# A change to a kernel

A Trainium2 kernel in raw Bass. Each change is traced through the code before it is run; then its result is given, and at the end why.

## The inputs

The reference program's inputs, by name, type and shape:

~~~text
x: float32 [16, 128, 512]
ctx_2048: float32 [16, 128, 512]
L0_attn_gamma: float32 [512]
L0_attn_Wq: float32 [512, 2048]
L0_attn_Wkv: float32 [512, 256]
L0_attn_Wo: float32 [2048, 512]
L0_xattn_w_in: float32 [384, 128]
L0_xattn_b_in: float32 [384]
L0_xattn_w_out: float32 [128, 128]
L0_xattn_b_out: float32 [128]
L0_xattn_w_ct: float32 [128, 128]
L0_xattn_b_ct: float32 [128]
L0_ffn_gate_w: float32 [2816, 512]
L0_ffn_down_w: float32 [512, 1408]
L0_ffn_gate_norm_w: float32 [512]
L0_ffn_down_norm_w: float32 [1408]
~~~

## The kernel

This version passes the check below. Parts that the changes do not touch are left out, as marked.

~~~python
import numpy as np
from contextlib import ExitStack
import concourse.bass as bass
from concourse import mybir
F32 = mybir.dt.float32
F32R = mybir.dt.float32r
BF16 = mybir.dt.bfloat16
ALU = mybir.AluOpType
ACT = mybir.ActivationFunctionType
AX = mybir.AxisListType
P = 128
B = 16
D = 512
KD = D // P
# ... lines 15 to 34 left out
    half = t["half"][:, 0:1].to_broadcast([P, B])
# ... lines 36 to 56 left out
            dve.tensor_tensor(t["scale"][:, :], t["r1"][:, :], t["r2"][:, :], ALU.mult).then_inc(dve_done, 1)
            dve.wait_ge(dve_done, 5)
        else:
            dve.tensor_copy(t["scale"][:, :], t["r1"][:, :]).then_inc(dve_done, 1)
            dve.wait_ge(dve_done, 2)
        dve.scalar_tensor_tensor(out=t["shift"][:, :], in0=mean, scalar=-1.0, in1=t["scale"][:, :],
                                 op0=ALU.mult, op1=ALU.mult)
# ... lines 64 to 66 left out
        def sem(name):
            return ctx.enter_context(nc.semaphore(name))
# ... lines 69 to 141 left out
def attention(nc, t):
    STEPS = U * NG
    TK = NG * P
    PAIRS = H // 2
# ... lines 146 to 149 left out
    with ExitStack() as ctx:
        def sb(name, shape, dt):
            return ctx.enter_context(nc.sbuf_tensor(f"a_{name}", shape, dt))
        def sem(name):
            return ctx.enter_context(nc.semaphore(f"a_{name}"))
# ... lines 155 to 178 left out
        rl = sb("rl", [P, 512], F32)
        oN = sb("oN", [P, 2, 512], F32)
        xh_ready = sem("xh_ready")
        q_full, q_free = sem("q_full"), sem("q_free")
# ... lines 183 to 188 left out
        lnl_ready, rl_ready = sem("lnl_ready"), sem("rl_ready")
        oN_ready = sem("oN_ready")
        y_full, x_new = sem("y_full"), sem("x_new")
        block = ctx.enter_context(nc.Block())
        def real(g):
            return not isinstance(g, int) or 0 <= g < G
# ... lines 195 to 235 left out
            def project(out, w_hi, w_lo):
                for k in range(KD):
                    pe.matmul(out, w_hi(k), xTh[:, k, :], start=(k == 0), stop=False)
                    pe.matmul(out, w_hi(k), xTl[:, k, :], start=False, stop=False)
                    mm = pe.matmul(out, w_lo(k), xTh[:, k, :], start=False, stop=(k == KD - 1))
                return mm
# ... lines 242 to 276 left out
            def values(g, par, s):
                cols = slice(s % NG * P, (s % NG + 1) * P)
                pe.wait_ge(pl_ready, done(g, STEPS, s))
                pe.wait_ge(oN_ready, free(g, STEPS, s))
                pe.wait_ge(rl_ready, free(g, STEPS, s))
                pe.matmul(Lb[:, :], t["onesR"][:, :], ph[:, :], start=True, stop=False)
                pe.matmul(Lb[:, :], t["onesR"][:, :], pl[:, :], start=False, stop=True)
                pe.matmul(Ob[:, :], vh[par][:, cols], ph[:, :], start=True, stop=False)
                pe.matmul(Ob[:, :], vh[par][:, cols], pl[:, :], start=False, stop=False)
                pe.matmul(Ob[:, :], vl[par][:, cols], ph[:, :], start=False, stop=True).then_inc(ol_full, 1)
# ... lines 287 to 318 left out
        def _(act):
# ... lines 320 to 322 left out
            def exponentials(g, s):
                act.wait_ge(s_shifted, done(g, STEPS, s, SH0))
                act.wait_ge(ol_full, free(g, STEPS, s))
                act.activation(pr[:, :], Sb[s % 2][:, :], ACT.Exp, scale=DH ** -0.5).then_inc(pr_ready, 1)
                act.wait_ge(pr_ready, done(g, STEPS, s, PR0))
                act.activation(ph[:, :], pr[:, :], ACT.Copy).then_inc(ph_ready, 1)
# ... lines 329 to 337 left out
            def step(g, par, s):
# ... lines 339 to 356 left out
        def _(pool):
# ... lines 358 to 363 left out
            def step(g, par, s):
                pg, ps = before(g, s, 1)
                if real(pg):
                    pool.wait_ge(ph_ready, done(pg, STEPS, ps))
                    pool.tensor_tensor(pl[:, :], pr[:, :], ph[:, :].bitcast(F32), ALU.subtract).then_inc(pl_ready, 1)
                if real(g):
                    pool.wait_ge(negm_ready, done(g, STEPS, s))
                    pool.wait_ge(s_shifted, free(g, STEPS, s))
                    pool.tensor_tensor(
                        Dg[0:32, :].rearrange("p (c i) -> p c i", i=32),
                        t["ident"][0:32, None, 0:32].to_broadcast([32, 16, 32]),
                        negm[:, :, None].to_broadcast([32, 16, 32]), ALU.mult).then_inc(dg_ready, 1)
                if s == STEPS - 2 and real(g + 1):
                    rotated_low(g + 1, 1 - par, 0)
                for pair_g, pair_par, m in pairs_at(g, par, s):
                    rotated_low(pair_g, pair_par, 1 + m)
            groups(pool, step)
        @block.vector
        def _(dve):
# ... lines 383 to 385 left out
            half = P // 2
            def rotate(g, par, r):
                n = KV + r
                width = rot_width(r)
                bank = qbank(par, n)
# ... lines 391 to 408 left out
            def maxima(g, s):
                dve.wait_ge(s_full, done(g, STEPS, s))
                dve.tensor_reduce(rmax[:, :], Sb[s % 2][:, :].rearrange("p (c i) -> p c i", i=32), AX.X, ALU.max,
                                  apply_transpose=True).then_inc(rmax_ready, 1)
                dve.wait_ge(rmax_ready, done(g, STEPS, s))
                for q in range(4):
                    dve.tensor_copy(mparts[:, q, :], rmax[32 * q:32 * q + 32, :]).then_inc(mparts_ready, 1)
                dve.wait_ge(mparts_ready, done(g, 4 * STEPS, 4 * s + 3))
                dve.wait_ge(dg_ready, free(g, STEPS, s))
                dve.tensor_reduce(negm[:, :], mparts[:, :, :].rearrange("p q c -> p c q"), AX.X, ALU.max,
                                  negate=True).then_inc(negm_ready, 1)
            def normalise(g, s):
                dve.wait_ge(rl_ready, done(g, STEPS, s, RL0))
                dve.wait_ge(y_full, free(g, STEPS, s))
                dve.tensor_tensor(oN[:, s % 2, :], Ob[:, :], rl[:, :], ALU.mult).then_inc(oN_ready, 1)
# ... lines 424 to 433 left out
            def step(g, par, s):
# ... lines 435 to 438 left out
                if s == STEPS - 2 and real(g + 1):
                    dve.wait_ge(v_hi, done(g + 1, 1, 0))
                    dve.tensor_tensor(vl[1 - par][:, :], qbank(1 - par, KV)[:, TK:2 * TK], vh[1 - par][:, :].bitcast(F32),
                                      ALU.subtract).then_inc(q_free, 1)
# ... lines 443 to 445 left out
                if s == STEPS - 3 and real(g + 1):
                    for j in range(NG):
                        dve.wait_ge(xT_hi, done(g + 1, NG, j))
                        cols = slice(j * P, (j + 1) * P)
                        dve.tensor_tensor(xTl[:, :, cols], qbank(1 - par, j)[:, :].rearrange("p (k c) -> p k c", k=KD),
                                          xTh[:, :, cols].bitcast(F32), ALU.subtract).then_inc(q_free, 1)
# ... lines 452 to 460 left out
                if s == STEPS - 4 and real(g + 1):
                    for j in range(NG):
                        b = (g + 1) * NG + j
                        row = t["X"][:, bass.ds(b, 1), :].rearrange("p a d -> p (a d)")
                        dve.tensor_scalar(xh[:, j, :], row, t["scale"][:, bass.ds(b, 1)], t["shift"][:, bass.ds(b, 1)],
                                          ALU.mult, ALU.add).then_inc(xh_ready, 1)
            groups(dve, step)
XH = 8
XD = P // XH
BAND = 64
TS = 64
NT = D // TS
PAIRS = XH // 2
WIN = 3 * TS
SLOTS = 8
Q_PARTS = (0, 1, 2, 0, 1, 0)
K_PARTS = (0, 0, 0, 1, 1, 2)
ROWS = len(Q_PARTS) * XD
SHIFTED = ROWS + 3
Q_RUNS = ((0, 0, 3), (3, 0, 2), (5, 0, 1))
K_RUNS = ((0, 0, 1), (1, 0, 1), (2, 0, 2), (4, 1, 2))
# ... lines 482 to 487 stand in the diff
        folded = ctx.enter_context(nc.semaphore("folded"))
        norm_gpsimd, norm_vector = norm_scales(nc, t, False, ctx)
        bv_out = ctx.enter_context(nc.psum_tensor("bv_out", [P, 512], F32))
        block = ctx.enter_context(nc.Block())
        band = ctx.enter_context(nc.sbuf_tensor("band_f32", [P, 3 * 4 * TS], F32))
        band_in = ctx.enter_context(nc.semaphore("band_in"))
        names = ("wqk", "bqk", "wv", "bv", "wout", "bout", "wct", "bct")
        @block.scalar
        def _(act):
            act.dma_start(band[:, :], dram["band"]).then_inc(band_in, 16)
            act.wait_ge(band_in, 16)
            act.activation(t["band"][:, :], band[:, :], ACT.Copy)
# ... lines 500 to 513 stand in the diff
        @block.vector
# ... lines 515 to 522 stand in the diff
def real(b):
    return not isinstance(b, int) or 0 <= b < B
def cross(nc, t, dram):
    with ExitStack() as ctx:
        def sb(name, shape, dt):
            return ctx.enter_context(nc.sbuf_tensor(f"x_{name}", shape, dt))
        def sem(name):
            return ctx.enter_context(nc.semaphore(f"x_{name}"))
        Sm = ctx.enter_context(nc.psum_tensor("Sm", [P, 2, 512], F32))
        Se = ctx.enter_context(nc.psum_tensor("Se", [P, 2, 512], F32))
# ... lines 533 to 588 stand in the diff
                p, hf = divmod(s, 2)
                for j in range(2):
                    first = 4 * hf + 2 * j
                    kind = {0: 0, NT - 2: 2}.get(first, 1)
                    masks = t["band"][:, kind * 4 * TS:(kind + 1) * 4 * TS].rearrange("p (a r c) -> p a r c", a=2, r=2)
                    for hh in range(2):
                        at = S[TS * hh:TS * hh + TS, j, 0:2 * WIN].rearrange("p (a w c) -> p a w c", a=2, w=3)[:, :, 0:3:2, :]
                        pe.matmul(at, t["ident_b"][:, TS * hh:TS * hh + TS], masks, start=True, stop=True, skip_group_check=True)
                for j in range(2):
                    for a in range(2):
                        tile = 4 * hf + 2 * j + a
# ... lines 600 to 729 stand in the diff
                            act.wait_ge(t["gate_sized"], s)
# ... lines 731 to 822 stand in the diff
                half = p // 2
# ... lines 824 to 882 stand in the diff
MAGIC = 1.5 * 2.0 ** 23
def setup_ffn(nc, t, dram):
    with ExitStack() as ctx:
        def sem(name):
            return ctx.enter_context(nc.semaphore(name))
        WIDTHS = (KD * 2 * F, KF * D)
# ... lines 889 to 905 left out
        def _(sp):
            sp.dma_start(w[1][:, :].rearrange("p (k n) -> p k n", k=KF), dram["downT"].rearrange("(k p) n -> p k n", p=P)).then_inc(down_in, 16)
            sp.wait_ge(down_in, 16)
        @block.gpsimd
        def _(pool):
            norm_gpsimd(pool)
            pool.dma_start(t["g1"][:, :], dram["g1"].rearrange("(a n) -> a n", a=1).to_broadcast([P, D])).then_inc(rows_in, 16)
            pool.dma_start(t["g2"][:, :], dram["g2"].rearrange("(a n) -> a n", a=1).to_broadcast([P, F])).then_inc(rows_in, 16)
            pool.wait_ge(rows_in, 32)
        @block.tensor
        def _(pe):
            for i in range(2):
                pe.wait_ge(sized, i + 1)
                pe.matmul(total[:, i:i + 1], t["ones"][:, :], size[:, i:i + 1], start=True, stop=True).then_inc(summed, 1)
        @block.scalar
        def _(act):
            def take_offset(n):
                i, a = PIECES[n]
                act.wait_ge(rounded, n + 1)
                act.activation(q[i][:, a:a + PIECE], w[i][:, a:a + PIECE], ACT.Copy, bias=-MAGIC).then_inc(whole, 1)
# ... lines 926 to 932 left out
        def _(dve):
            def factors(i):
                dve.wait_ge(summed, i + 1)
                dve.tensor_scalar(mean[:, i:i + 1], total[:, i:i + 1], 1.0 / (P * WIDTHS[i]), EPS, ALU.mult, ALU.max).then_inc(chain, 1)
# ... lines 937 to 973 left out
def ffn(nc, t, out):
    H0 = 2
    with ExitStack() as ctx:
        def sb(name, shape, dt):
            return ctx.enter_context(nc.sbuf_tensor(f"f_{name}", shape, dt))
        def sem(name):
            return ctx.enter_context(nc.semaphore(f"f_{name}"))
# ... lines 981 to 1026 left out
        def _(pe):
            def gate_up(b, par, c):
                lo, hi = CHUNKS[c]
                i = (par + c) % 2
                pe.wait_ge(h_ready, free(b, NC, c))
                for bank, at in ((Gb[i], 0), (Ub[i], F)):
                    for k in range(KD):
                        w = k * 2 * F + at
                        mm = pe.matmul(bank[:, 0:hi - lo], xqT[par][:, k * P:(k + 1) * P], t["gateQ"][:, w + lo:w + hi],
                                       start=(k == 0), stop=(k == KD - 1))
                mm.then_inc(gu_full, 1)
            def step(b, par):
# ... lines 1039 to 1042 left out
                if real(b - 1):
# ... lines 1044 to 1046 left out
                    for k in range(KF):
                        mm = pe.transpose(T2[:, k * P:(k + 1) * P], hq[:, k * P:(k + 1) * P], t["ident_b"][:, :])
# ... lines 1049 to 1116 left out
                    pool.tensor_tensor(rms[:, :], hms[:, :], t["half"][:, :], ALU.pow).then_inc(rms_ready, 1)
# ... lines 1118 to 1135 left out
        def _(dve):
            dve.sem_inc(h_ready, H0)
            def row(name, b):
                return t[name][:, bass.ds(b, 1), :].rearrange("p a d -> p (a d)")
# ... lines 1140 to 1142 left out
                dve.tensor_scalar(xn[:, :], row("X", b), t["scale"][:, bass.ds(b, 1)], t["shift"][:, bass.ds(b, 1)],
                                  ALU.mult, ALU.add).then_inc(xn_ready, 1)
# ... lines 1145 to 1167 left out
            def hidden(b, par, c):
                lo, hi = CHUNKS[c]
# ... lines 1170 to 1179 left out
            def hidden_maximum(b, c):
                lo, hi = CHUNKS[c]
# ... lines 1182 to 1208 left out
            def step(b, par):
# ... lines 1210 to 1237 left out
def program(nc, dram, out):
    with ExitStack() as ctx:
        def sb(name, shape, dt):
            return ctx.enter_context(nc.sbuf_tensor(name, shape, dt))
        t = {
            "X": sb("X", [P, B, D], F32),
            "ident": sb("ident", [P, P], F32), "ident_b": sb("ident_b", [P, P], BF16),
            "ones": sb("ones", [P, P], F32), "onesR": sb("onesR", [P, P], F32R),
            "half": sb("half", [P, 1], F32), "Dg": sb("Dg", [P, 512], F32R),
# ... lines 1247 to 1252 left out
        with ExitStack() as own:
            def sa(name, shape, dt):
                t[name] = own.enter_context(nc.sbuf_tensor(name, shape, dt))
# ... lines 1256 to 1269 left out
        t["gate_in"] = gate_stack.enter_context(nc.semaphore("gate_in"))
        t["gate_sized"] = gate_stack.enter_context(nc.semaphore("gate_sized"))
        with ExitStack() as own:
            def sa(name, shape, dt):
                t[name] = own.enter_context(nc.sbuf_tensor(name, shape, dt))
            sa("band", [P, 3 * 4 * TS], BF16)
# ... lines 1276 to 1291 stand in the diff
            def sa(name, shape, dt):
                t[name] = own.enter_context(nc.sbuf_tensor(name, shape, dt))
            sa("gateQ", [P, KD * 2 * F], BF16)
            sa("downQ", [P, KF * D], BF16)
            sa("g1", [P, D], F32)
            sa("g2", [P, F], F32)
# ... lines 1298 to 1300 left out
def constants():
# ... lines 1302 to 1305 left out
    row, col = np.arange(P)[:, None] % TS, np.arange(TS)[None, :]
    below, above = np.where(col >= row, 0.0, -BIG), np.where(col <= row, 0.0, -BIG)
    none = np.full((P, TS), -BIG)
    return {
        "band": np.concatenate([none, above, below, above, below, above, below, above, below, above, below, none], axis=1).astype(np.float32),
        "ident": np.eye(P, dtype=np.float32),
        "cos": np.concatenate([cos, cos]).astype(np.float32),
        "sinS": np.concatenate([sin, -sin]).astype(np.float32),
        "causal": np.where(key > query, -BIG, 0.0).astype(np.float32),
    }
def cross_layout(w_in, b_in, w_out, b_out, w_ct, b_ct):
    cols = (np.arange(XD)[:, None] + np.arange(XH)[None, :] * XD).reshape(-1)
# ... lines 1318 to 1327 stand in the diff
def kernel(**inputs):
    import concourse.bacc as _bacc
    from concourse.bass_utils import run_bass_kernel_spmd as _run
    nc = _bacc.Bacc("TRN2", target_bir_lowering=False, num_devices=1)
    arrays = {f"in_{name}": np.ascontiguousarray(inputs[key]) for name, key in INS.items()}
    laid_out = cross_layout(*[inputs["L0_xattn_" + name] for name in ("w_in", "b_in", "w_out", "b_out", "w_ct", "b_ct")])
    laid_out |= {"gateT": np.asarray(inputs["L0_ffn_gate_w"]).T, "downT": np.asarray(inputs["L0_ffn_down_w"]).T}
    arrays |= {f"in_{name}": np.ascontiguousarray(a) for name, a in (constants() | laid_out).items()}
    dram = {name[3:]: nc.dram_tensor(name, a.shape, mybir.dt.from_np(a.dtype), kind="ExternalInput").ap()
# ... lines 1337 to 1341 left out
~~~

## The check

Each version is built for the chip and then run in the instruction-level simulator with its race detector on. The run must end, and the outputs must be finite and agree with the reference within bounds. A version can fail by a data race, a semaphore race, a deadlock, NaN or inf, wrong values, a read of memory that it has not written, or a refusal by the build. The simulator fills memory that was never written with NaN and refuses most reads of bytes that still belong to an earlier tile.

## Change 1, to the kernel above

~~~diff
--- before.py
+++ after.py
@@ -482,6 +482,8 @@
 GATE_PIECES = 8
 def window(tile):
     return max(0, (tile - 1) * TS), min(D, (tile + 2) * TS)
+def slot_of(p, hh):
+    return p // 2 * 4 + hh * 2 + p % 2
 def setup_cross(nc, t, dram):
     with ExitStack() as ctx:
         w_in = ctx.enter_context(nc.semaphore("w_in"))
@@ -500,14 +502,17 @@
         @block.sync
         def _(sp):
             for name in names:
-                sp.dma_start(t[name][:, :], dram[name]).then_inc(w_in, 16)
+                dst = t[name][:, :, :] if name == "wout" else t[name][:, :]
+                sp.dma_start(dst, dram[name]).then_inc(w_in, 16)
             sp.wait_ge(w_in, 16 * len(names))
             sp.dma_start(t["gate_f32"][:, :].rearrange("p (k n) -> p k n", k=KD),
                          dram["gateT"].rearrange("(k p) n -> p k n", p=P)).then_inc(t["gate_in"], 16)
         @block.tensor
         def _(pe):
             pe.wait_ge(w_in, 16 * len(names))
-            pe.matmul(bv_out[:, 0:1], t["wout"][:, :], t["bv"][:, :], start=True, stop=True).then_inc(folded, 1)
+            for hh in range(2):
+                mm = pe.matmul(bv_out[:, 0:1], t["wout"][:, hh, :], t["bv"][:, hh:hh + 1], start=(hh == 0), stop=(hh == 1))
+            mm.then_inc(folded, 1)
         @block.gpsimd
         def _(pool):
             norm_gpsimd(pool)
@@ -515,8 +520,9 @@
         def _(dve):
             norm_vector(dve, (lambda: dve.memset(t["Vw"][1][:, :, :], 1.0),))
             dve.memset(t["Vw"][0][:, :, :], 1.0)
-            for i in range(2):
-                dve.memset(t["K"][i][ROWS:SHIFTED, :, :], 1.0)
+            dve.memset(t["mx"][:, :, :], 0.0)
+            for k in t["K"]:
+                dve.memset(k[ROWS:SHIFTED, :, :], 1.0)
             dve.wait_ge(w_in, 16 * len(names))
             dve.wait_ge(folded, 1)
             dve.tensor_tensor(t["bo"][:, :], bv_out[:, 0:1], t["bout"][:, :], ALU.add)
@@ -533,56 +539,39 @@
         XY = ctx.enter_context(nc.psum_tensor("XY", [P, 2, 512], F32))
         Ab = ctx.enter_context(nc.psum_tensor("Ab", [P, 512], F32))
         Bb = ctx.enter_context(nc.psum_tensor("Bb", [P, 512], F32))
-        x1 = [sb(f"x1{i}", [P, D], F32) for i in range(2)]
-        Q, K, Vw = t["Q"], t["K"], t["Vw"]
+        x1 = [sb(f"x1{i}", [P, D], F32) for i in range(3)]
+        Q, K, Vw, mx = t["Q"], t["K"], t["Vw"], t["mx"]
         qp, kp = sb("qp", [P, 3, D], BF16), sb("kp", [P, 3, D], BF16)
         qr, kr = sb("qr", [P, D], F32), sb("kr", [P, D], F32)
-        mx = sb("mx", [P, 2, 16], F32)
-        mr = [sb(f"mr{i}", [16, P], F32) for i in range(2)]
-        m3 = [sb(f"m3{i}", [16, 3, P], BF16) for i in range(2)]
-        ex = [sb(f"ex{i}", [P, PAIRS, NT * WIN], F32) for i in range(2)]
-        oU = sb("oU", [P, 2, D], F32)
-        oN = sb("oN", [P, D], F32)
-        rl = sb("rl", [P, D], F32)
+        mr = [sb(f"mr{i}", [32, TS], F32) for i in range(2)]
+        m3 = [sb(f"m3{i}", [32, 3, TS], BF16) for i in range(2)]
+        ex = sb("ex", [P, PAIRS, NT * WIN], F32)
+        oU, rl = sb("oU", [P, 2, D], F32), sb("rl", [P, 2, D], F32)
         gate = sb("gate", [P, D], F32)
         ctxb = sb("ctxb", [P, D], F32)
         parts = {"q": nc.dram_tensor("q_parts", (3, P, D), BF16, kind="Internal").ap(),
                  "k": nc.dram_tensor("k_parts", (3, P, D), BF16, kind="Internal").ap()}
         x1_ready = sem("x1_ready")
         q_full, k_full, v_full, t_full = sem("q_full"), sem("k_full"), sem("v_full"), sem("t_full")
-        out_full, wct_full, pv_begun, pv_full = sem("out_full"), sem("wct_full"), sem("pv_begun"), sem("pv_full")
+        out_full, wct_full, pv_full = sem("out_full"), sem("wct_full"), sem("pv_full")
         q_high, q_rest, q_mid, q_low = sem("q_high"), sem("q_rest"), sem("q_mid"), sem("q_low")
         k_high, k_rest, k_mid, k_low = sem("k_high"), sem("k_rest"), sem("k_mid"), sem("k_low")
-        q_kept, k_kept = sem("q_kept"), sem("k_kept")
-        parts_free, rows_free = sem("parts_free"), sem("rows_free")
-        qk_in = [sem(f"qk_in{i}") for i in range(2)]
+        q_kept, k_kept, q_in, k_in = sem("q_kept"), sem("k_kept"), sem("q_in"), sem("k_in")
         m_high, m_rest, m_mid, m_low = sem("m_high"), sem("m_rest"), sem("m_mid"), sem("m_low")
         m_in = [sem(f"m_in{i}") for i in range(2)]
         sm_full, mx_ready, se_full, ex_ready = sem("sm_full"), sem("mx_ready"), sem("se_full"), sem("ex_ready")
-        v_ready, o_ready, o_in = sem("v_ready"), sem("o_ready"), sem("o_in")
+        v_ready, o_ready, sums_ready = sem("v_ready"), sem("o_ready"), sem("sums_ready")
         ln_ready, rl_ready, oN_ready = sem("ln_ready"), sem("rl_ready"), sem("oN_ready")
         gate_ready, ctx_in, y_ready, x_new = sem("gate_ready"), sem("ctx_in"), sem("y_ready"), sem("x_new")
         block = ctx.enter_context(nc.Block())
-        QK_IN = 16 * (len(Q_RUNS) + len(K_RUNS))
-        M_IN = 16 * 6
-        O_IN = 16 * 4
-        def wait(eng, signal, count, most=None):
-            if isinstance(count, int):
-                if most is not None:
-                    count = min(count, most)
-                if count <= 0:
-                    return
-            eng.wait_ge(signal, count)
-        def steps(eng, step):
-            for b in range(-2, 3):
-                step(b, b % 2)
-            with eng.Fori(0, 5) as i:
-                step(i * 2 + 3, 1)
-                step(i * 2 + 4, 0)
-            for b in range(B - 3, B + 2):
-                step(b, b % 2)
-        def row(name, b):
-            return t[name][:, bass.ds(b, 1), :].rearrange("p a d -> p (a d)")
+        Q_IN, K_IN = 16 * len(Q_RUNS), 16 * len(K_RUNS)
+        M_IN = 16 * 3
+        def wait(eng, signal, count):
+            if count > 0:
+                eng.wait_ge(signal, count)
+        def steps(step):
+            for b in range(-3, B + 2):
+                step(b)
         @block.tensor
         def _(pe):
             def unit(S, rows, s, still, moving):
@@ -600,130 +589,134 @@
                         lo, hi = window(tile)
                         col = a * WIN + lo - (tile - 1) * TS
                         for hh in range(2):
-                            h = p + 4 * hh
+                            h = slot_of(p, hh)
                             mm = pe.matmul(S[TS * hh:TS * hh + TS, j, col:col + hi - lo],
                                            still[0:rows, h, tile * TS:(tile + 1) * TS], moving[0:rows, h, lo:hi],
                                            start=False, stop=True, skip_group_check=True)
                 return mm
-            def maximum_scores(b, par, s):
-                if s % 4 == 0:
-                    wait(pe, qk_in[s // 4], QK_IN * (b + 1))
+            def maximum_scores(b, s):
+                if s == 0:
+                    wait(pe, q_in, Q_IN * (b + 1))
+                    wait(pe, k_in, K_IN * (b + 1))
                 wait(pe, mx_ready, SLOTS * b + s)
-                unit(Sm, ROWS, s, Q[par], K[par]).then_inc(sm_full, 1)
-            def shifted_scores(b, par, s):
+                unit(Sm, ROWS, s, Q[b % 3], K[b % 3]).then_inc(sm_full, 1)
+            def shifted_scores(b, s):
                 if s % 4 == 0:
                     wait(pe, m_in[s // 4], M_IN * (b + 1))
                 wait(pe, ex_ready, SLOTS * b + s)
-                unit(Se, SHIFTED, s, K[par], Q[par]).then_inc(se_full, 1)
+                unit(Se, SHIFTED, s, K[b % 3], Q[b % 3]).then_inc(se_full, 1)
             def maxima_turned(b, half):
                 wait(pe, mx_ready, SLOTS * b + 4 * half + 4)
-                pe.transpose(Bb[0:16, 0:P], mx[:, half, :], t["ident"][:, :]).then_inc(t_full, 1)
-            def project(bank, b, par, at):
+                pe.matmul(Bb[0:32, 0:TS], mx[:, half, 16:48], t["ident"][:, 0:TS], start=True, stop=False)
+                pe.matmul(Bb[0:32, 0:TS], mx[:, half, 0:32], t["ident"][:, TS:P], start=False, stop=True).then_inc(t_full, 1)
+            def project(b, at):
                 wait(pe, x1_ready, b + 1)
-                return pe.matmul(bank[:, :], t["wqk"][:, at:at + P], x1[par][:, :], start=True, stop=True)
-            def values(b, par):
+                return pe.matmul(Ab[:, :], t["wqk"][:, at:at + P], x1[b % 3][:, :], start=True, stop=True)
+            def values(b):
                 wait(pe, ex_ready, SLOTS * (b + 1))
                 wait(pe, v_ready, b + 1)
                 wait(pe, o_ready, b)
-                pe.sem_inc(pv_begun, 1)
                 for tile in range(NT):
                     lo, hi = window(tile)
                     at = tile * WIN + lo - (tile - 1) * TS
                     for p in range(PAIRS):
                         for hh in range(2):
-                            mm = pe.matmul(XY[32 * p:32 * p + 32, hh, lo:hi], Vw[par][TS * hh:TS * hh + TS, tile, 32 * p:32 * p + 32],
-                                           ex[par][TS * hh:TS * hh + TS, p, at:at + hi - lo],
+                            mm = pe.matmul(XY[32 * p:32 * p + 32, hh, lo:hi], Vw[b % 2][TS * hh:TS * hh + TS, tile, 32 * p:32 * p + 32],
+                                           ex[TS * hh:TS * hh + TS, p, at:at + hi - lo],
                                            start=(tile == 0), stop=True, skip_group_check=True)
                 mm.then_inc(pv_full, 1)
-            def step(b, par):
+            def step(b):
                 for s in range(SLOTS):
                     if real(b + 1):
-                        maximum_scores(b + 1, 1 - par, s)
-                    if real(b):
-                        shifted_scores(b, par, s)
+                        maximum_scores(b + 1, s)
                     if s == 0:
                         if real(b):
                             wait(pe, gate_ready, b - 1)
                             maxima_turned(b, 1)
-                        if real(b + 2):
-                            wait(pe, v_ready, b + 1)
-                            project(Ab, b + 2, par, 0).then_inc(q_full, 1)
-                    if s == 1 and real(b + 2):
-                        wait(pe, m_rest, 2 * (b + 1))
-                        project(Bb, b + 2, par, P).then_inc(k_full, 1)
-                    if s == 2 and real(b - 1):
-                        values(b - 1, 1 - par)
+                        if real(b + 1):
+                            wait(pe, k_rest, min(b + 3, B))
+                            for c in range(KD):
+                                mm = pe.matmul(Ab[:, c * P:(c + 1) * P], x1[(b + 1) % 3][:, c * P:(c + 1) * P], t["wv"][:, :],
+                                               start=True, stop=True)
+                            mm.then_inc(v_full, 1)
+                        if real(b - 1):
+                            values(b - 1)
+                    if real(b):
+                        shifted_scores(b, s)
                     if s == 3 and real(b - 2):
-                        wait(pe, q_rest, b + 3, B)
+                        wait(pe, v_ready, min(b + 2, B))
+                        wait(pe, y_ready, b - 1)
                         wait(pe, x_new, b - 2)
-                        wait(pe, y_ready, b - 1)
                         pe.matmul(Ab[:, :], t["wct"][:, :], gate[:, :], start=True, stop=True).then_inc(wct_full, 1)
                     if s == 4 and real(b + 1):
-                        wait(pe, k_rest, b + 3, B)
+                        wait(pe, m_rest, 2 * (b + 1))
                         maxima_turned(b + 1, 0)
-                    if s == 5 and real(b + 1):
-                        wait(pe, q_rest, b + 3, B)
+                    if s == 5 and real(b + 3):
+                        wait(pe, v_ready, b + 2)
                         wait(pe, x_new, b - 1)
-                        for c in range(KD):
-                            mm = pe.matmul(Ab[:, c * P:(c + 1) * P], x1[1 - par][:, c * P:(c + 1) * P], t["wv"][:, :],
-                                           start=True, stop=True)
-                        mm.then_inc(v_full, 1)
-                    if s == 7 and real(b - 1):
-                        wait(pe, m_rest, 2 * (b + 1) + 1, 2 * B)
+                        project(b + 3, 0).then_inc(q_full, 1)
+                    if s == 6 and real(b - 1):
+                        wait(pe, m_rest, min(2 * (b + 1) + 1, 2 * B))
                         wait(pe, oN_ready, b)
-                        pe.matmul(Bb[:, :], t["wout"][:, :], oN[:, :], start=True, stop=True).then_inc(out_full, 1)
-            steps(pe, step)
+                        for hh in range(2):
+                            mm = pe.matmul(Bb[:, :], t["wout"][:, hh, :], oU[:, hh, :], start=(hh == 0), stop=(hh == 1))
+                        mm.then_inc(out_full, 1)
+                    if s == 7 and real(b + 3):
+                        wait(pe, q_rest, b + 4)
+                        project(b + 3, P).then_inc(k_full, 1)
+            steps(step)
         @block.scalar
         def _(act):
             act.preload_act_table_set("natural_log_exp_and_others")
-            def exponentials(b, par, s):
+            def exponentials(b, s):
                 p, hf = divmod(s, 2)
                 wait(act, se_full, SLOTS * b + s + 1)
                 if s == 0:
-                    wait(act, pv_full, b - 1)
-                act.activation(ex[par][:, p, 4 * hf * WIN:4 * (hf + 1) * WIN].rearrange("p (j c) -> p j c", j=2),
+                    wait(act, pv_full, b)
+                act.activation(ex[:, p, 4 * hf * WIN:4 * (hf + 1) * WIN].rearrange("p (j c) -> p j c", j=2),
                                Se[:, :, 0:2 * WIN], ACT.Exp, scale=XD ** -0.5).then_inc(ex_ready, 1)
             def maxima_high(b, half):
                 wait(act, t_full, 2 * b + half + 1)
                 wait(act, m_in[half], M_IN * b)
-                act.activation(m3[half][:, 0, :], Bb[0:16, 0:P], ACT.Copy).then_inc(m_high, 1)
-            def high(bank, dst, bias, b, full, kept, ready):
+                act.activation(m3[half][:, 0, :], Bb[0:32, 0:TS], ACT.Copy).then_inc(m_high, 1)
+            def high(dst, bias, b, full, kept, ready):
                 wait(act, full, b + 1)
                 wait(act, kept, 16 * b)
-                act.activation(dst[:, 0, :], bank[:, :], ACT.Identity, bias=bias).then_inc(ready, 1)
+                act.activation(dst[:, 0, :], Ab[:, :], ACT.Identity, bias=bias).then_inc(ready, 1)
             def middle(dst, rest, b, rest_ready, ready):
                 wait(act, rest_ready, b + 1)
                 act.activation(dst[:, 1, :], rest[:, :], ACT.Copy).then_inc(ready, 1)
-            def step(b, par):
+            def step(b):
                 for s in range(SLOTS):
-                    if s == 0 and real(b - 2):
-                        wait(act, out_full, b - 1)
-                        wait(act, wct_full, b - 2)
-                        act.activation(gate[:, :], Bb[:, :], ACT.Relu, bias=t["bo"][:, 0:1]).then_inc(gate_ready, 1)
-                    if s == 1 and real(b):
-                        maxima_high(b, 1)
-                    if s == 1 and real(b + 2):
-                        high(Ab, qp, t["bqk"][:, 0:1], b + 2, q_full, q_kept, q_high)
-                    if s == 2 and real(b + 2):
-                        high(Bb, kp, t["bqk"][:, 1:2], b + 2, k_full, k_kept, k_high)
-                        middle(qp, qr, b + 2, q_rest, q_mid)
-                    if s == 3:
+                    if s == 0:
+                        if real(b + 2):
+                            high(kp, t["bqk"][:, 1:2], b + 2, k_full, k_kept, k_high)
+                        if real(b):
+                            maxima_high(b, 1)
                         if real(b - 1):
                             wait(act, pv_full, b)
-                            wait(act, o_in, O_IN * (b - 1))
+                            wait(act, out_full, b - 1)
                             act.activation(oU[:, :, :], XY[:, :, :], ACT.Copy).then_inc(o_ready, 1)
-                        if real(b + 2):
-                            middle(kp, kr, b + 2, k_rest, k_mid)
+                    if s == 1 and real(b + 2):
+                        middle(kp, kr, b + 2, k_rest, k_mid)
+                    if s == 3 and real(b - 1):
+                        wait(act, sums_ready, b)
+                        act.activation(rl[:, :, :], rl[:, :, :], ACT.Ln).then_inc(ln_ready, 1)
+                        wait(act, ln_ready, b)
+                        act.activation(rl[:, :, :], rl[:, :, :], ACT.Exp, scale=-1.0).then_inc(rl_ready, 1)
                     if s == 5 and real(b + 1):
                         maxima_high(b + 1, 0)
-                    if s == 6 and real(b - 1):
-                        wait(act, o_in, O_IN * b)
-                        act.activation(rl[:, :], rl[:, :], ACT.Ln).then_inc(ln_ready, 1)
-                        wait(act, ln_ready, b)
-                        act.activation(rl[:, :], rl[:, :], ACT.Exp, scale=-1.0).then_inc(rl_ready, 1)
+                    if s == 6 and real(b + 3):
+                        high(qp, t["bqk"][:, 0:1], b + 3, q_full, q_kept, q_high)
+                    if s == 7 and real(b + 3):
+                        middle(qp, qr, b + 3, q_rest, q_mid)
                     if real(b):
-                        exponentials(b, par, s)
-                    if isinstance(b, int) and b == B - 1:
+                        exponentials(b, s)
+                    if s == 7 and real(b - 1):
+                        wait(act, out_full, b)
+                        wait(act, wct_full, b - 1)
+                        act.activation(gate[:, :], Bb[:, :], ACT.Relu, bias=t["bo"][:, 0:1]).then_inc(gate_ready, 1)
+                    if b == B - 1:
                         if s == 0:
                             act.wait_ge(t["gate_in"], 16)
                         else:
@@ -731,92 +724,78 @@
                         n = KD * 2 * F // GATE_PIECES
                         act.activation(t["junk"][:, :], t["gate_f32"][:, s * n:(s + 1) * n], ACT.Abs,
                                        accum_out=t["gate_part"][:, s:s + 1]).then_inc(t["gate_sized"], 1)
-            steps(act, step)
+            steps(step)
         @block.gpsimd
         def _(pool):
             def maxima_low(b, half):
                 n = 2 * b + half
                 wait(pool, m_rest, n + 1)
-                pool.tensor_tensor(m3[half][:, 1, :], mr[half][:, :], t["ones"][0:16, :], ALU.mult).then_inc(m_mid, 1)
+                pool.tensor_tensor(m3[half][:, 1, :], mr[half][:, :], t["ones"][0:32, 0:TS], ALU.mult).then_inc(m_mid, 1)
                 wait(pool, m_mid, n + 1)
                 pool.tensor_tensor(m3[half][:, 2, :], mr[half][:, :], m3[half][:, 1, :], ALU.subtract).then_inc(m_low, 1)
             def low(dst, rest, b, mid, ready):
                 wait(pool, mid, b + 1)
                 pool.tensor_tensor(dst[:, 2, :], rest[:, :], dst[:, 1, :], ALU.subtract).then_inc(ready, 1)
-            def step(b, par):
-                for s in range(SLOTS):
-                    if s == 0 and real(b - 2):
-                        wait(pool, gate_ready, b - 1)
-                        wait(pool, ctx_in, 16 * (b - 1))
-                        pool.tensor_tensor(gate[:, :], gate[:, :], ctxb[:, :], ALU.mult).then_inc(y_ready, 1)
-                    if s == 1 and real(b):
-                        maxima_low(b, 1)
-                    if s == 2 and real(b + 2):
-                        low(qp, qr, b + 2, q_mid, q_low)
-                    if s == 3 and real(b + 2):
-                        low(kp, kr, b + 2, k_mid, k_low)
-                    if s == 5 and real(b + 1):
-                        maxima_low(b + 1, 0)
-                    if s == 6 and real(b - 1):
-                        wait(pool, rl_ready, b)
-                        pool.tensor_tensor(oN[:, :], oN[:, :], rl[:, :], ALU.mult).then_inc(oN_ready, 1)
-            steps(pool, step)
+            def step(b):
+                if real(b + 2):
+                    low(qp, qr, b + 2, q_mid, q_low)
+                if real(b):
+                    maxima_low(b, 1)
+                if real(b - 2):
+                    wait(pool, gate_ready, b - 1)
+                    wait(pool, ctx_in, 16 * (b - 1))
+                    pool.tensor_tensor(gate[:, :], gate[:, :], ctxb[:, :], ALU.mult).then_inc(y_ready, 1)
+                if real(b + 2):
+                    low(kp, kr, b + 2, k_mid, k_low)
+                if real(b - 1):
+                    wait(pool, rl_ready, b)
+                    pool.tensor_tensor(oU[:, :, :], oU[:, :, :], rl[:, :, :], ALU.mult).then_inc(oN_ready, 1)
+                if real(b + 1):
+                    maxima_low(b + 1, 0)
+            steps(step)
         @block.sync
         def _(sp):
-            def keep(name, src, b, done_sem, kept):
-                for half in range(2):
-                    wait(sp, qk_in[half], QK_IN * b)
-                sp.sem_inc(parts_free, 1)
+            def keep(name, src, b, done_sem, read, runs, kept):
+                wait(sp, read, runs * b)
                 wait(sp, done_sem, b + 1)
                 sp.dma_start(parts[name].rearrange("j p t -> p j t"), src[:, :, :]).then_inc(kept, 16)
-            def spread(b, par, half, last):
-                wait(sp, se_full, last)
-                sp.sem_inc(rows_free, 1)
-                wait(sp, q_kept, 16 * (b + 1))
-                wait(sp, k_kept, 16 * (b + 1))
-                for tiles, name, runs in ((Q, "q", Q_RUNS), (K, "k", K_RUNS)):
-                    for to, first, n in runs:
-                        rows = parts[name][first:first + n].rearrange("j (d g h) t -> (j d) g (h t)", d=XD, g=2)
-                        sp.dma_start(tiles[par][to * XD:(to + n) * XD, :, :].rearrange("r (g h) t -> r g (h t)", g=2)[:, :, half * 2 * D:(half + 1) * 2 * D],
-                                     rows[:, :, half * 2 * D:(half + 1) * 2 * D]).then_inc(qk_in[half], 16)
-            def maxima_rows(b, par, half):
+            def spread(name, tiles, runs, b, kept, landed):
+                wait(sp, kept, 16 * (b + 1))
+                wait(sp, se_full, SLOTS * (b - 2))
+                for to, first, n in runs:
+                    sp.dma_start(tiles[b % 3][to * XD:(to + n) * XD, :, :].rearrange("r h t -> r (h t)"),
+                                 parts[name][first:first + n].rearrange("j (d h) t -> (j d) (h t)", d=XD)).then_inc(landed, 16)
+            def maxima_rows(b, half):
                 wait(sp, m_low, 2 * b + half + 1)
                 for k in range(3):
-                    for hh in range(2):
-                        to = bass.AP(Q[par], (ROWS + k) * XH * D + (half * 2 + 4 * hh) * D, [[XH * D, 1], [TS, 16], [1, TS]])
-                        sp.dma_start(to, m3[half][:, k, TS * hh:TS * hh + TS]).then_inc(m_in[half], 16)
-            def step(b, par):
-                if real(b + 1):
-                    spread(b + 1, 1 - par, 1, SLOTS * b)
+                    to = bass.AP(Q[b % 3], (ROWS + k) * XH * D + half * 4 * D, [[XH * D, 1], [TS, 32], [1, TS]])
+                    sp.dma_start(to, m3[half][:, k, :]).then_inc(m_in[half], 16)
+            def step(b):
+                if real(b + 2):
+                    keep("q", qp, b + 2, q_low, q_in, Q_IN, q_kept)
                 if real(b):
-                    maxima_rows(b, par, 1)
+                    maxima_rows(b, 1)
+                if real(b + 2):
+                    keep("k", kp, b + 2, k_low, k_in, K_IN, k_kept)
                 if real(b - 1):
                     wait(sp, y_ready, b - 1)
-                    sp.dma_start(ctxb[:, :], dram["ctx"][bass.ds(b - 1, 1), :, :].rearrange("a t d -> t (a d)")).then_inc(ctx_in, 16)
+                    sp.dma_start(ctxb[:, :], dram["ctx"][b - 1]).then_inc(ctx_in, 16)
                 if real(b + 2):
-                    keep("q", qp, b + 2, q_low, q_kept)
-                    keep("k", kp, b + 2, k_low, k_kept)
-                if real(b - 1):
-                    wait(sp, o_ready, b)
-                    wait(sp, out_full, b - 1)
-                    for hh in range(2):
-                        sp.dma_start(oN[TS * hh:TS * hh + TS, :], oU[0:P:2, hh, :]).then_inc(o_in, 16)
-                        sp.dma_start(rl[TS * hh:TS * hh + TS, :], oU[1:P:2, hh, :]).then_inc(o_in, 16)
+                    spread("q", Q, Q_RUNS, b + 2, q_kept, q_in)
+                    spread("k", K, K_RUNS, b + 2, k_kept, k_in)
                 if real(b + 1):
-                    maxima_rows(b + 1, 1 - par, 0)
-                if real(b + 2):
-                    spread(b + 2, par, 0, SLOTS * b + 4)
-            steps(sp, step)
+                    maxima_rows(b + 1, 0)
+            steps(step)
         @block.vector
         def _(dve):
-            def normalised(b, par):
-                wait(dve, v_full, b - 1)
-                dve.tensor_scalar(x1[par][:, :], row("X", b), t["scale"][:, bass.ds(b, 1)], t["shift"][:, bass.ds(b, 1)],
+            def normalised(b):
+                wait(dve, v_full, b - 2)
+                dve.tensor_scalar(x1[b % 3][:, :], t["X"][:, b, :], t["scale"][:, b:b + 1], t["shift"][:, b:b + 1],
                                   ALU.mult, ALU.add).then_inc(x1_ready, 1)
-            def rest(bank, src, dst, bias, b, high_ready, low_ready, ready):
+            def rest(src, dst, bias, b, high_ready, low_ready, ready):
                 wait(dve, high_ready, b + 1)
                 wait(dve, low_ready, b)
-                dve.scalar_tensor_tensor(out=dst[:, :], in0=bank[:, :], scalar=bias, in1=src[:, 0, :],
+                dve.scalar_tensor_tensor(out=dst[:, :], in0=Ab[:, :], scalar=bias, in1=src[:, 0, :],
                                          op0=ALU.add, op1=ALU.subtract).then_inc(ready, 1)
             def maxima(b, s):
                 p, hf = divmod(s, 2)
@@ -824,59 +803,65 @@
                 wait(dve, sm_full, SLOTS * b + s + 1)
                 if s % 4 == 0:
                     wait(dve, t_full, 2 * b - 1 + half)
-                at = (p % 2) * NT + 4 * hf
+                at = 16 + (p % 2) * NT + 4 * hf
                 dve.tensor_reduce(mx[:, half, at:at + 4].rearrange("p (j a) -> p j a", j=2),
                                   Sm[:, :, 0:2 * WIN].rearrange("p j (a c) -> p j a c", a=2), AX.X, ALU.max,
                                   negate=True).then_inc(mx_ready, 1)
             def maxima_rest(b, half):
                 wait(dve, m_high, 2 * b + half + 1)
                 wait(dve, m_low, 2 * b + half - 1)
-                dve.tensor_tensor(mr[half][:, :], Bb[0:16, 0:P], m3[half][:, 0, :], ALU.subtract).then_inc(m_rest, 1)
-            def head_values(b, par):
+                dve.tensor_tensor(mr[half][:, :], Bb[0:32, 0:TS], m3[half][:, 0, :], ALU.subtract).then_inc(m_rest, 1)
+            def head_values(b):
                 wait(dve, v_full, b + 1)
                 wait(dve, pv_full, b - 1)
                 for hh in range(2):
                     for odd in range(2):
-                        dst = Vw[par][TS * hh:TS * hh + TS, odd:NT:2, 0:P:2]
-                        src = Ab[TS * odd:TS * odd + TS, :].rearrange("p (c n) -> p c n", c=KD)[:, :, hh * TS:(hh + 1) * TS]
+                        dst = Vw[b % 2][TS * hh:TS * hh + TS, odd:NT:2, :].rearrange("p c (q u d) -> p c q u d", q=PAIRS, u=2)[:, :, :, 0, :]
+                        src = Ab[TS * odd:TS * odd + TS, :].rearrange("p (c y q d) -> p c y q d", c=KD, y=2, q=PAIRS)[:, :, hh]
                         ins = dve.tensor_copy(dst, src)
                 ins.then_inc(v_ready, 1)
             def statistics(b):
                 wait(dve, x_new, b + 1)
                 dve.bn_stats(t["stats"][:, b, :], t["X"][:, b, :])
-            def step(b, par):
-                if isinstance(b, int) and b == -2:
-                    normalised(0, 0)
+            def step(b):
+                if b == -3:
+                    normalised(0)
                 for s in range(SLOTS):
-                    if s == 1 and real(b):
-                        maxima_rest(b, 1)
-                    if s == 1 and real(b + 2):
-                        rest(Ab, qp, qr, t["bqk"][:, 0:1], b + 2, q_high, q_low, q_rest)
-                    if s == 2 and real(b + 2):
-                        rest(Bb, kp, kr, t["bqk"][:, 1:2], b + 2, k_high, k_low, k_rest)
+                    if s == 0 and real(b + 2):
+                        rest(kp, kr, t["bqk"][:, 1:2], b + 2, k_high, k_low, k_rest)
+                    if real(b + 1):
+                        maxima(b + 1, s)
+                    if s == 0:
+                        if real(b):
+                            maxima_rest(b, 1)
+                        if real(b + 1):
+                            head_values(b + 1)
+                    if s == 1 and real(b - 1):
+                        wait(dve, o_ready, b)
+                        wait(dve, oN_ready, b - 1)
+                        dve.stream_shuffle(rl[:, :, :].rearrange("p a c -> p (a c)"), oU[:, :, :].rearrange("p a c -> p (a c)"),
+                                           [XD + i % XD for i in range(32)]).then_inc(sums_ready, 1)
+                    if s == 2 and real(b + 4):
+                        normalised(b + 4)
                     if s == 4 and real(b - 2):
                         wait(dve, wct_full, b - 1)
-                        dve.scalar_tensor_tensor(out=row("X", b - 2), in0=Ab[:, :], scalar=t["bct"][:, 0:1], in1=row("X", b - 2),
+                        dve.scalar_tensor_tensor(out=t["X"][:, b - 2, :], in0=Ab[:, :], scalar=t["bct"][:, 0:1], in1=t["X"][:, b - 2, :],
                                                  op0=ALU.add, op1=ALU.add).then_inc(x_new, 1)
                     if s == 5 and real(b + 1):
                         maxima_rest(b + 1, 0)
-                    if s == 6 and real(b + 1):
-                        head_values(b + 1, 1 - par)
                     if s == 6 and real(b + 3):
-                        normalised(b + 3, 1 - par)
-                    if real(b + 1):
-                        maxima(b + 1, s)
-                    if isinstance(b, int) and b >= B - 1 and s % 2 == 1:
+                        rest(qp, qr, t["bqk"][:, 0:1], b + 3, q_high, q_low, q_rest)
+                    if b >= B - 1 and s % 2 == 1:
                         first = (b - B + 1) * 4 + s // 2
                         if b < B + 1 and first < B - 2:
                             for at in (first, first + 8):
                                 if at < B - 2:
                                     statistics(at)
-                if isinstance(b, int) and b == B:
+                if b == B:
                     statistics(B - 2)
-                if isinstance(b, int) and b == B + 1:
+                if b == B + 1:
                     statistics(B - 1)
-            steps(dve, step)
+            steps(step)
 CHUNKS = [(c, min(F, c + 512)) for c in range(0, F, 512)]
 NC = len(CHUNKS)
 assert NC == 3
@@ -1276,16 +1261,17 @@
             sa("wqk", [P, 2 * P], F32)
             sa("bqk", [P, 2], F32)
             sa("wv", [P, P], F32)
-            sa("bv", [P, 1], F32)
-            sa("wout", [P, P], F32)
+            sa("bv", [P, 2], F32)
+            sa("wout", [P, 2, P], F32)
+            sa("mx", [P, 2, 48], F32)
             sa("bout", [P, 1], F32)
             sa("bo", [P, 1], F32)
             sa("wct", [P, P], F32)
             sa("bct", [P, 1], F32)
             sa("junk", [P, KD * 2 * F // GATE_PIECES], F32)
             t["Vw"] = [own.enter_context(nc.sbuf_tensor(f"Vw{i}", [P, NT, P], F32)) for i in range(2)]
-            t["Q"] = [own.enter_context(nc.sbuf_tensor(f"Q{i}", [P, XH, D], BF16)) for i in range(2)]
-            t["K"] = [own.enter_context(nc.sbuf_tensor(f"K{i}", [P, XH, D], BF16)) for i in range(2)]
+            t["Q"] = [own.enter_context(nc.sbuf_tensor(f"Q{i}", [P, XH, D], BF16)) for i in range(3)]
+            t["K"] = [own.enter_context(nc.sbuf_tensor(f"K{i}", [P, XH, D], BF16)) for i in range(3)]
             setup_cross(nc, t, dram)
             cross(nc, t, dram)
         with ExitStack() as own:
@@ -1318,10 +1304,15 @@
     cols = np.concatenate([cols, P + cols])
     w_in, w_out = np.asarray(w_in), np.asarray(w_out)
     b_in, b_out, b_ct = np.asarray(b_in), np.asarray(b_out), np.asarray(b_ct)
+    heads = np.array([[slot_of(p, hh) for p in range(PAIRS)] for hh in range(2)])
+    dims = (heads[:, :, None] * XD + np.arange(XD)).reshape(-1)
+    bv, wout = np.zeros((PAIRS, 2, XD, 2), np.float32), np.zeros((PAIRS, 2, XD, 2, P), np.float32)
+    bv[:, 0] = b_in[2 * P + dims].reshape(2, PAIRS, XD).transpose(1, 2, 0)
+    wout[:, 0] = w_out.T[dims].reshape(2, PAIRS, XD, P).transpose(1, 2, 0, 3)
     return {
         "wqk": w_in[cols].T, "bqk": b_in[cols].reshape(2, P).T,
-        "wv": w_in[2 * P:].T, "bv": b_in[2 * P:].reshape(P, 1),
-        "wout": w_out.T, "bout": b_out.reshape(P, 1), "wct": np.asarray(w_ct), "bct": b_ct.reshape(P, 1),
+        "wv": w_in[2 * P + dims].T, "bv": bv.reshape(P, 2),
+        "wout": wout.reshape(P, 2, P), "bout": b_out.reshape(P, 1), "wct": np.asarray(w_ct), "bct": b_ct.reshape(P, 1),
     }
 INS = {"x": "x", "gamma": "L0_attn_gamma", "Wq": "L0_attn_Wq", "Wkv": "L0_attn_Wkv", "Wo": "L0_attn_Wo",
        "ctx": "ctx_2048", "g1": "L0_ffn_gate_norm_w", "g2": "L0_ffn_down_norm_w"}
~~~

### Trace

1. Diff, in order.
 - `slot_of` is new: head slot = `p//2*4 + hh*2 + p%2`.
 - `setup_cross`: a 3-D `wout` DMA, two accumulating matmuls into `bv_out[:, 0:1]`, a memset of `mx`, ones rows over three `K`.
 - `cross` storage: `x1`, `Q`, `K` triple; `ex` single; `mr`/`m3` 32 rows by 64; `oU`/`rl` are `[P,2,D]`; `oN` is gone; semaphores `q_in`, `k_in`, `sums_ready`; `M_IN` = 48; full unroll over b = -3..17.
 - PE: V, wct, Q and K projections all use bank `Ab`; `Bb` holds turned maxima and the output projection. Q and K of b+3 come at s5 and s7.
 - ACT, Pool, SP, DVE: blocks moved to match; sums broadcast by `stream_shuffle`.
 - `program`: shapes of `bv`, `wout`, `mx`; three `Q` and `K`. `cross_layout`: permuted `wv`, `bv`, `wout`.

2. Space. `Q` and `K` grow by 2 × 8192 B, `x1` by 2048, `rl` by 2048, `wout` by 512, `mx` by 256 net. `ex` loses 4*8*192*4 = 24576 B and `oN` 2048. The total shrinks. PSUM: `Sm` 2, `Se` 2, `XY` 2, `Ab`, `Bb` = 8 banks, as before.

3. Do the head layouts agree? `dims` is ordered (hh, p, d), so `Ab` columns are c*128 + hh*64 + p*16 + d, matching `(c y q d)` with `[:, :, hh]`. The destination `(q u d)` with u = 0 puts values in columns 32q+d and leaves ones in 32q+16..31. `XY[32p+16..]` therefore holds sums. The shuffle list is 16 + i%16, so every row of a group of 32 gets a sum. `wout[:, 0]` and `bv[:, 0]` are (4,16,2,P) and (4,16,2), and rows with u = 1 are zero. These agree.

4. Do the turned maxima land correctly? Maxima occupy columns 16..31 of 48, with the rest zero from `dve.memset(t["mx"][:, :, :], 0.0)`. The stationary `16:48` gives rows 0..15 from partitions 0..63. The stationary `0:32` gives rows 16..31 from partitions 64..127. The second matmul adds onto bits set by the first over the same 32 × 64 region. Row r = hh*16 + (p%2)*8 + tile, and r*64 equals the offset of slot `hh*2+p%2` plus tile*64, so `[TS, 32]` from `half*4*D` is right. Three DMAs give 48 = `M_IN`.

5. `mx` reuse: `maxima(b, s)` at s%4 == 0 waits `t_full` ≥ 2b-1+half. `maxima_turned(b-1, half)` raises it to 2(b-1)+half+1 = 2b-1+half. Closed.

6. Single `ex`: the first exponential of b waits `pv_full` ≥ b, meaning `values(b-1)` is finished. PE issues `values(b-1)` at s0 before `shifted_scores(b, 0)`, and the exponential needs that score. No cycle appears, since `values(b-1)` needs only `ex_ready` ≥ 8b, `v_ready` ≥ b and `o_ready` ≥ b-1, all from earlier steps.

7. `Ab` in a middle trip, b = 5. V(6) waits `k_rest` ≥ 8, the readers of K(7). wct(3) waits `v_ready` ≥ 7. Q(8) waits `v_ready` ≥ 7 and `x_new` ≥ 4. K(8) waits `q_rest` ≥ 9. Every predecessor is drained; `k_rest` also follows ACT's read because `rest` waits `k_high`.

8. `Ab` in the tail. Step 13 has no Q or K (16 is not real), so V(15) at step 14 follows wct(11). Is DVE's read for `x_new` = 12 finished? V(15) itself waits only `k_rest` ≥ 16. Ahead of it, `maximum_scores(15, 0)` waits `mx_ready` ≥ 120, raised by DVE at step 13 s7, behind the s4 read on DVE. The Trainium skill gives VectorE a strict FIFO and states that the next op does not start until the pipe empties. That covers the tail.

9. `Ab` in the first trips. b = -3: at s5 `real(0)` holds, and `project(0, 0)` waits `x1_ready` ≥ 1 and writes Q(0). At s7 it waits `q_rest` ≥ 1, and `project(0, P).then_inc(k_full, 1)` writes K(0) into `Ab`.
 b = -2: `real(b + 1)` is `real(-1)`, false. That skips `maximum_scores` with its `q_in`/`k_in` waits, and the V block with the only `wait(pe, k_rest, min(b + 3, B))`. `real(b)` and `real(b-1)` are false too. The next PE work is s5, `real(1)`: `wait(pe, v_ready, 0)` and `wait(pe, x_new, -3)` issue nothing, because `wait` acts only for count > 0. Then `project(1, 0)` waits `x1_ready` ≥ 2 and overwrites all 512 columns of `Ab` with `start=True`.

10. Could `x1_ready` ≥ 2 order it after the K(0) reads? DVE runs `normalised(0)` at the start of step -3 and `normalised(1)` at s2 of the same step. Its `rest` for Q(0) comes at s6 and for K(0) at s0 of step -2. PE has already waited `q_rest` ≥ 1, so `x1_ready` is already 2. It orders nothing.

11. Readers of K(0) in `Ab`: ACT at step -2 s0, `high(kp, ..., 0, k_full, ...)`, started by `k_full` ≥ 1; DVE at step -2 s0, `rest(kp, kr, ...)`, started by `k_high` ≥ 1. Neither count is awaited by PE before Q(1). PE goes from K(0) straight to Q(1) in the same bank and quadrants while ACT starts reading. The bank holds one 512-column result, so there is no second buffer. The Trainium skill names such TensorE-write against ScalarE or VectorE read on one bank and quadrant a `PSUM_COLLISION`. K(1) at s7 does wait `q_rest` ≥ 2, but that is after the overwrite.

12. Did the old order have a closing line? K lived in `Bb`, and the second Q projection followed `maximum_scores(0, 0)`, which waited `qk_in` and hence both kept parts. Moving projections one step earlier and placing K in `Ab` removes that cover for the first pair.

13. Remaining places, briefly. `Bb`: the output matmul at s6 waits `m_rest` 2(b+1)+1, and `maxima_turned(b, 1)` waits `gate_ready` ≥ b-1 from ACT's Relu of the previous step. `oU`: ACT waits `out_full` ≥ b-1 before rewriting, and `rl` is rewritten after `oN_ready` ≥ b-1. `x1[b%3]` is rewritten after `v_full` ≥ b-2, the V of b-3. `Q[b%3]` is rewritten after `se_full` ≥ 8(b-2). These hold.

14. Weighing: the layouts and steady state check out. The missing `k_rest` wait at b = -2 holds on every schedule and is met at the very start of `cross`, before any output could be wrong. The stale or overwritten K(0) would also spoil values, but the unordered access comes first. Forecast: a data race on PSUM `Ab` between the Q(1) projection and the reads of K(0).

Verdict before the run: it fails with a data race (chance of passing: 4 in 100).

### Result

The version failed with a data race.

~~~text
PsumBankConflict: PSUM bank conflict (core 0): Activation READ(Ab) and the earlier PE WRITE(Ab) both use PSUM bank 6, partitions 0-31, and nothing orders them: the earlier instruction is PE instruction #2789 and engine Activation is only synchronized with PE instructions through #2788.
Prior Instruction I-4246 :  PE Matmult wait:S[x_x1_ready]>=2 out=[dt.float32@Ab_set:[[512, 128], [1, 512]]] in=[dt.float32@x_x11_set:[[512, 128], [1, 512]], dt.float32@wqk_set:[[256, 128], [1, 128]]] start_tensor_calc=True stop_tensor_calc=True tile_size=(128, 128) tile_position=(0, 0)  update:S[x_q_full]++1
Current Instruction I-9146 : ACT Activation wait:S[x_k_full]>=1 out=[dt.bfloat16@x_kp_set:[[1536, 128], [1, 512]]] in=[dt.float32@Ab_set:[[512, 128], [1, 512]], dt.float32@bqk_set+1:[[2, 128], [1, 1]], 1, 0] func=ActivationFunctionType.Identity  update:S[x_k_high]++1
~~~

## Trying a fix

Steps 9 to 11 found this. PE I-4246, waiting `x_x1_ready`>=2, is Q(1)'s projection; ACT I-9146, waiting `x_k_full`>=1, is `high` reading K(0) from `Ab`. PE #2789 follows the synchronized #2788. Q(1) must wait for `k_rest` >= 1, which follows both readers.

~~~diff
--- before.py
+++ after.py
@@ -655,4 +655,5 @@
                         wait(pe, v_ready, b + 2)
                         wait(pe, x_new, b - 1)
+                        wait(pe, k_rest, b + 3)
                         project(b + 3, 0).then_inc(q_full, 1)
                     if s == 6 and real(b - 1):
~~~

At b = -2 the new wait asks for `k_rest` >= 1. DVE raises it at s0 of its step -2, after `k_high`, and neither reader needs Q(1), so no cycle forms. At b = -3 the count is 0; from b = -1 the V block already waited for the same count. `Bb` and the tail recount cleanly, and no storage changes. The remaining risk is a later fault or a value error hidden until now. Chance of passing: 85 in 100.

The patched version passed the check.

In the passing run the check reports no second fault behind the race; the patched version was not run on a chip. The wait cures the fault: it holds back Q(1) until K(0) has been read. From b = -1 on, `wait(pe, k_rest, min(b + 3, B))` already asks for the same count, so all that is given up is an overlap the shared `Ab` never allowed.

## Why change 1 failed

The rule comes from the message and from the Trainium skill's PSUM page: TensorE writing while ScalarE reads one bank and quadrant raises a collision with wrong data. ACT and DVE could also read Q(1) where K(0) should still stand.

Before the change, K was projected into `Bb`, which it shared with the turned maxima and the output projection, and `maximum_scores(0, ...)` stood ahead of the second Q projection with its `qk_in` wait.

The trace in hindsight. Steps 9 to 11 decided it. The DVE read named in step 11 had the same gap, though the message reports the ACT read; `k_rest` covers both.

Step 8 gives the pipe rule too broadly with "the next op does not start until the pipe empties": the page it draws on adds that a next op that is not held starts earlier. What carries the tail is VectorE's strict FIFO, with the read ahead of the instruction that raises `mx_ready`. The counts in step 8 (120, 12, 16) recount correctly, and the run of the patched version reports no race in that tail; on a chip this was not run.

To carry over. When writes to a shared PSUM bank are moved in a pipeline, check the first and last trips as well as the middle ones: a guard such as `real(...)` can drop the block holding the only wait on the bank's readers, and here a count of zero or less emits no wait.
